# A change to a kernel

A Trainium2 kernel in raw Bass. Each change is traced through the code before it is run; then its result is given, and at the end why.

## The inputs

From the reference program:

~~~python
kernel_name = 'mk_conv_attn_hybrid_d4_conv_nchw1024_r4_a5df83'
~~~

The reference program's inputs, by name, type and shape:

~~~text
x: float32 [4, 256, 16, 16]
L0_conv_w1: float32 [64, 256, 1, 1]
L0_conv_gn1_scale: float32 [64]
L0_conv_gn1_bias: float32 [64]
L0_conv_w_off: float32 [27, 64, 3, 3]
L0_conv_b_off: float32 [27]
L0_conv_w2: float32 [64, 64, 3, 3]
L0_conv_gn2_scale: float32 [64]
L0_conv_gn2_bias: float32 [64]
L0_conv_w3: float32 [256, 64, 1, 1]
L0_conv_gn3_scale: float32 [256]
L0_conv_gn3_bias: float32 [256]
L1_conv_in_proj_w: float32 [768, 256]
L1_conv_in_proj_b: float32 [768]
L1_conv_dw_w: float32 [256, 1, 3]
L1_conv_dw_b: float32 [256]
L1_conv_dbc_w: float32 [34, 256]
L1_conv_dbc_b: float32 [34]
L1_conv_A_log: float32 [2, 8]
L1_conv_Dparam: float32 [2]
L1_conv_mobius: float32 [2, 4]
L1_conv_out_proj_w: float32 [256, 256]
L1_conv_out_proj_b: float32 [256]
L2_attn_w_qkv: float32 [256, 768]
L2_attn_w_proj: float32 [256, 256]
L2_attn_b_proj: float32 [256]
L2_ffn_gate_w: float32 [8, 256]
L2_ffn_w1: float32 [8, 512, 256]
L2_ffn_w2: float32 [8, 256, 512]
L2_ffn_w3: float32 [8, 512, 256]
L3_attn_Wq: float32 [256, 256]
L3_attn_Wk: float32 [256, 256]
L3_attn_Wv: float32 [256, 256]
L3_attn_Wo: float32 [256, 256]
L3_attn_bo: float32 [256]
L3_ffn_Wg: float32 [256, 8]
L3_ffn_W1: float32 [8, 256, 1024]
L3_ffn_W2: float32 [8, 256, 1024]
L3_ffn_W3: float32 [8, 1024, 256]
~~~

## The kernel

This version passes the check below. Parts that the changes do not touch are left out, as marked.

~~~python
from contextlib import ExitStack
import numpy as np
import concourse.bass as bass
from concourse import mybir
F32 = mybir.dt.float32
BF16 = mybir.dt.bfloat16
I32 = mybir.dt.int32
U32 = mybir.dt.uint32
ACT = mybir.ActivationFunctionType
ALU = mybir.AluOpType
AX_X = mybir.AxisListType.X
P = 128
B, C, HW = 4, 256, 16
N = HW * HW
TOK = B * N
CT = C // P
NT = N // P
TT = TOK // P
# ... lines 19 to 23 left out
E = 8
HALF = P // 2
MAXBLK = ((2 * TOK + E * (HALF - 1)) // HALF + 1) // 2
# ... lines 27 to 36 left out
        self.scale = sb(f"{name}_scale", [parts, cols])
# ... lines 38 to 107 left out
        self.before = take(NT, N)
        self.iota = take(N)
        self.cplx = take(6, N + NT)
        self.value = take(HEADS, N + NT)
# ... lines 112 to 117 left out
        self.s_rank = sem("rank_steps")
        self.s_order = sem("order_ready")
        self.steps = 0
# ... lines 121 to 128 left out
    def step(self, dve, ins):
        self.steps += 1
        ins.then_inc(self.s_mob, 1)
        dve.wait_ge(self.s_mob, self.steps)
# ... lines 133 to 184 left out
def deformable_conv(nc, sem, sbuf, psum, k):
    with ExitStack() as ctx:
        def sb(name, shape, dt=F32):
            return ctx.enter_context(nc.sbuf_tensor(name, shape, dt))
# ... lines 189 to 215 left out
        s_x = sem("x_loaded")
        s_w1 = sem("w1_loaded")
        s_w = sem("l0_weights_loaded")
# ... lines 219 to 244 left out
        GROUP = 2
# ... lines 246 to 272 left out
        def _(dve):
# ... lines 274 to 294 left out
            for b in range(B):
                shape = [P, NT * 2 * TAPS, HW]
                tiles = slice(NT * b, NT * b + NT)
# ... lines 298 to 300 left out
            def mask_hats(b):
                tiles = slice(NT * b, NT * b + NT)
# ... lines 303 to 349 left out
            xs = x[:].rearrange("p t b n -> p (t b) n")
# ... lines 351 to 365 left out
        def _(act):
# ... lines 367 to 391 left out
            for b in range(B):
                for j in range(BANKS):
# ... lines 394 to 396 left out
                    if J % 2 == 0:
                        act.wait_ge(s_tr, J + 1)
                        act.activation(weights_t[:, b, GROUP * j:GROUP * j + GROUP, :].rearrange("p a n -> p (a n)"),
                                       psum[:, J % 4, :], ACT.Copy).then_inc(s_ea, 1)
            g2.deviation(act)
            act.wait_ge(g2.s_affine, g2.READY)
            for i in range(B // 2):
                act.activation(r2[:, i, :], deformed[:, i, :], ACT.Relu,
                               bias=g2.shift[:, i:i + 1], scale=g2.scale[:, i:i + 1]).then_inc(s_r2, 1)
# ... lines 406 to 413 left out
            for i in range(1, CT * B, 2):
                act.activation(k.h[:].rearrange("p t b n -> p (t b) n")[:, i, :],
                               k.x1[:].rearrange("p t b n -> p (t b) n")[:, i, :], ACT.Identity,
                               bias=g4.shift[:, i:i + 1], scale=g4.scale[:, i:i + 1]).then_inc(s_h1, 1)
        @block.tensor
        def _(pe):
            pe.wait_ge(s_w1, 16)
            pe.wait_ge(s_x, 16)
# ... lines 422 to 427 left out
            pe.wait_ge(s_w, LOADED)
# ... lines 429 to 489 left out
def selective_scan(nc, sem, sbuf, psum, k):
# ... lines 491 to 493 left out
    with ExitStack() as ctx:
        def sb(name, shape, dt=F32):
            return ctx.enter_context(nc.sbuf_tensor(name, shape, dt))
# ... lines 497 to 506 left out
        xs = sb("xs", [P, CT, B, N + 2])
# ... lines 508 to 529 left out
        s_w = sem("l1_weights_loaded")
# ... lines 531 to 536 left out
        s_xt = sem("xf_transposed")
# ... lines 538 to 577 left out
        def _(sp):
            for dst, src in ((w_in, k.dram["w_in"]), (b_in, k.dram["b_in"]), (dw, k.dram["dw"])):
                sp.dma_start(dst[:], src).then_inc(s_w_in, 16)
            for dst, src in ((w_dbc, k.dram["w_dbc"]), (b_dbc, k.dram["b_dbc"]), (a_log, k.dram["a_log"]), (d_skip, k.dram["d_skip"]),
                             (w_out, k.dram["w_out"]), (b_out, k.dram["b_out"]), (select, k.dram["select"])):
                sp.dma_start(dst[:], src).then_inc(s_w, 16)
# ... lines 584 to 587 left out
        def _(pool):
            pool.memset(xs[:, :, :, 0:1], 0.0).then_inc(s_zero, 1)
            pool.memset(xs[:, :, :, N + 1:N + 2], 0.0).then_inc(s_zero, 1)
# ... lines 591 to 606 left out
        def _(dve):
# ... lines 608 to 611 left out
            for t in range(CT):
                dve.wait_ge(s_silu, t + 1)
                dve.wait_ge(s_zero, 2)
                dve.tensor_scalar(conv[:, t], xs[:, t, :, 0:N], dw[:, t, 0:1], dw[:, t, 3:4], ALU.mult, ALU.add).then_inc(s_cv, 1)
# ... lines 616 to 623 left out
            dve.wait_ge(s_w, LOADED)
            dve.tensor_tensor(dbc[:].rearrange("p t h j -> p t (h j)"), psum[:, 6, 0:TT * W].rearrange("p (t w) -> p t w", w=W),
                              b_dbc[:].unsqueeze(1).broadcast_to([P, TT, W]), ALU.add).then_inc(s_so, 1)
# ... lines 627 to 631 left out
            dve.tensor_scalar(soft[:, U1], soft[:, U1], 1.0, None, ALU.subtract).then_inc(s_so, 1)
# ... lines 633 to 636 left out
            dve.reciprocal(soft[:, TMP], soft[:, AB]).then_inc(s_so, 1)
            dve.wait_ge(s_so, 6)
            dve.tensor_tensor(soft[:, LN], soft[:, LN], soft[:, TMP], ALU.mult).then_inc(s_so, 1)
            dve.scalar_tensor_tensor(soft[:, EX], soft[:, U1], 0.0, soft[:, EX], ALU.is_equal, ALU.mult).then_inc(s_so, 1)
# ... lines 641 to 657 left out
            for h in range(HEADS):
# ... lines 659 to 662 left out
                dve.tensor_tensor(rest[:], permuted, parts[:, h, :], ALU.subtract).then_inc(s_rest, 1)
                dve.wait_ge(s_mid, h + 1)
                dve.tensor_tensor(parts[2 * QROWS:3 * QROWS, h, :], rest[2 * QROWS:3 * QROWS], parts[2 * QROWS:3 * QROWS, h, :],
                                  ALU.subtract).then_inc(s_parts, 1)
# ... lines 667 to 698 left out
            def add_bias(i):
# ... lines 700 to 702 left out
                dve.tensor_tensor(silu_out[:, i % DEEP, :].rearrange("p (a c) -> p a c", a=2),
                                  psum[:, i, :].rearrange("p (a c) -> p a c", a=2),
                                  b_out[:].unsqueeze(1).broadcast_to([P, 2, C]), ALU.add).then_inc(s_ob, 1)
# ... lines 706 to 715 left out
        def scanned(act, pair):
            h, half = pair // 2, pair % 2
            act.wait_ge(s_acc, S * (pair + 1))
            act.activation(y_scan[:, h, BANK * half:BANK * half + BANK], psum[:, 6 + pair % 2, :],
                           ACT.Copy).then_inc(s_ys, 1)
        @block.scalar
        def _(act):
# ... lines 723 to 739 left out
            act.wait_ge(s_w, LOADED)
            act.activation(a_neg[:], a_log[:], ACT.Exp).then_inc(s_sa, 1)
            act.wait_ge(s_ab, 1)
            act.activation(soft[:, EX], soft[:, AB], ACT.Exp, scale=-1.0).then_inc(s_sa, 1)
            for i in range(TT // 2):
                act.wait_ge(s_xt, i + 1)
                act.activation(xf_t[:, 2 * i:2 * i + 2, :].rearrange("p a n -> p (a n)"), psum[:, i, :], ACT.Copy).then_inc(s_xto, 1)
# ... lines 747 to 749 left out
            act.activation(rows[:, :, :, 0, 0:S], rows[:, :, :, 0, 0:S], ACT.Exp, scale=-1.0).then_inc(s_sa, 1)
            for i in range(2 * CT, 3 * CT):
                silu_in(i)
            def take_channels(h):
                act.wait_ge(s_xp, h + 1)
                act.activation(x_perm[:, h, :], psum[:, 4 + 2 * h:6 + 2 * h, :].rearrange("p a n -> p (a n)"),
                               ACT.Copy).then_inc(s_xpo, 1)
            for h in range(HEADS):
                act.wait_ge(s_rp, h + 1)
                act.activation(parts[:, h, :], psum[0:3 * QROWS, 2 * h:2 * h + 2, :].rearrange("p a n -> p (a n)"),
                               ACT.Copy).then_inc(s_hi, 1)
# ... lines 761 to 764 left out
                act.activation(parts[2 * QROWS:3 * QROWS, h, :], rest[2 * QROWS:3 * QROWS], ACT.Copy).then_inc(s_mid, 1)
            take_channels(HEADS - 1)
            for i in range(STEPS):
# ... lines 768 to 770 left out
                act.activation(dtb[:, i % DEEP, :], psum[:, 2 + i % 2, :], ACT.Copy).then_inc(s_dtb, 1)
# ... lines 772 to 776 left out
            for i in range(TT // 2):
                act.wait_ge(s_yt, i + 1)
                act.activation(y_t[:, 2 * i:2 * i + 2, :].rearrange("p a n -> p (a n)"), psum[:, i, :], ACT.Copy).then_inc(s_yto, 1)
# ... lines 780 to 783 left out
        def _(pe):
# ... lines 785 to 803 left out
            pe.wait_ge(s_w, LOADED)
# ... lines 805 to 811 left out
            for i in range(TT // 2):
# ... lines 813 to 816 left out
                last.then_inc(s_xt, 1)
# ... lines 818 to 904 left out
class LayerNorm:
# ... lines 906 to 918 left out
        for T in (2 * i, 2 * i + 1):
            dve.bn_stats(self.raw[:, T, :], t[:, T, :]).then_inc(self.s_raw, 1)
        for T in (2 * i, 2 * i + 1):
# ... lines 922 to 931 left out
    def normalise(self, dve, t, out, i):
        dve.wait_ge(self.s_sd, i + 1)
        dve.reciprocal(self.rstd[:, 2 * i:2 * i + 2], self.sd[:, 2 * i:2 * i + 2]).then_inc(self.s_rstd, 1)
        dve.wait_ge(self.s_rstd, i + 1)
        for T in (2 * i, 2 * i + 1):
            dve.tensor_scalar(out[:, T, :], t[:, T, :], self.moments[:, T, 0:1], self.rstd[:, T:T + 1],
                              ALU.subtract, ALU.mult).then_inc(self.s_out, 1)
# ... lines 939 to 944 left out
def square_identity(pe, k, bank, times):
    for _ in range(times):
        pe.matmul(bank[:, 0:P], k.ident_sb[:], k.ident_sb[:], start=True, stop=True)
# ... lines 948 to 950 left out
GROUP = 8
GROUPS = B * AH // GROUP
SLOTS_G = 4
# ... lines 954 to 971 left out
def attention(nc, sem, sbuf, psum, k, w, causal, tag, prefetch):
    with ExitStack() as ctx:
        def sb(name, shape, dt=F32):
            return ctx.enter_context(nc.sbuf_tensor(f"{tag}_{name}", shape, dt))
        def sm(name):
            return sem(f"{tag}_{name}")
# ... lines 978 to 983 left out
        h_t = k.x1[:].rearrange("p t b n -> p t (b n)")
# ... lines 985 to 999 left out
        s_w = sm("weights_loaded")
        s_ones = sm("constants_set")
        s_ones_rows = sm("ones_rows_loaded")
        s_ht = sm("h_transposed")
        s_hto = sm("h_t_out")
        s_qk = sm("qk_projected")
        s_hi = sm("high_part")
        s_r = sm("remainder")
# ... lines 1008 to 1032 left out
        UNITS = GROUP // 2
# ... lines 1034 to 1044 left out
        def _(sp):
            for dst, src in ((wqkv, w["wqkv"]), (w_proj, w["w_proj"]), (b_proj, w["b_proj"])):
                sp.dma_start(dst[:], src).then_inc(s_w, 16)
            if causal:
                sp.dma_start(later[:], k.dram["later"]).then_inc(s_w, 16)
# ... lines 1050 to 1056 left out
            for g in range(SLOTS_G):
                b, t = image_and_half(g)
                for which in range(2):
                    for part, done in enumerate((s_hi, s_mid, s_lo)):
                        sp.wait_ge(done, 2 * t + which + 1)
                        for c, combo in enumerate(COMBOS):
                            if combo[which] == part:
                                sp.dma_start((stack_q, stack_k)[which][c:STACK:len(COMBOS), g],
                                             parts[:, t, which, part, N * b:N * b + N]).then_inc(s_first[g], 16)
# ... lines 1066 to 1072 left out
        def _(pool):
            pool.memset(values[:, :, :, HD:], 1.0).then_inc(s_ones, 1)
            pool.wait_ge(s_ones, 1)
            pool.wait_ge(s_w, 16 * WEIGHTS)
            pool.wait_ge(ln.s_out, TT)
            pool.tensor_tensor(k.t[:], k.t[:], b_proj[:].unsqueeze(1).broadcast_to([P, TT, C]), ALU.add).then_inc(s_bias, 1)
# ... lines 1079 to 1099 left out
        def _(dve):
            ln.image_by_image(dve, k.t, normed)
            def take_rest(i):
                dve.wait_ge(s_hi, i + 1)
                dve.tensor_tensor(rest[:, i % 2, 0:BANK], psum[:, split_bank(i), :], part_of(i, 0), ALU.subtract).then_inc(s_r, 1)
            def take_low(i):
                dve.wait_ge(s_mid, i + 1)
                dve.tensor_tensor(part_of(i, 2), rest[:, i % 2, 0:BANK], part_of(i, 1), ALU.subtract).then_inc(s_lo, 1)
# ... lines 1108 to 1110 left out
            def take_max(i):
# ... lines 1112 to 1121 left out
                dve.tensor_reduce(maxima[:, g, :, h], psum[:, i % 2, :].rearrange("p (t m) -> p t m", t=NT),
                                  AX_X, ALU.max).then_inc(s_mx, 1)
            def negate(g):
                dve.wait_ge(s_nh, g + 1)
                dve.scalar_tensor_tensor(negated[:, g % SLOTS_G, 1, :], psum[0:GROUP, 0, 0:N], -1.0,
                                         negated[:, g % SLOTS_G, 0, :], ALU.mult, ALU.subtract).then_inc(s_nl, 1)
            def divide(g):
                turned = psum[:, 6 + g % 2, :].rearrange("p (a h d) -> p a h d", a=NT, h=GROUP)
                dve.wait_ge(s_ct, g + 1)
                dve.reciprocal(inverse[:, g % 2], turned[:, :, :, HD]).then_inc(s_inv, 1)
                dve.wait_ge(s_inv, g + 1)
                dve.tensor_tensor(ctx_t[:, g % 2].rearrange("p a (h d) -> p a h d", d=HD), turned[:, :, :, 0:HD],
                                  inverse[:, g % 2].unsqueeze(3).broadcast_to([P, NT, GROUP, HD]), ALU.mult).then_inc(s_div, 1)
# ... lines 1135 to 1140 left out
            if causal:
                dve.wait_ge(s_w, 16 * WEIGHTS)
# ... lines 1143 to 1165 left out
        def _(act):
            ln.deviation(act)
            def take_turned(i):
                act.wait_ge(s_ht, i + 1)
                act.activation(h_t[:, :, N * i:N * i + N], psum[:, 4 + i, :].rearrange("p (t n) -> p t n", t=CT),
                               ACT.Copy).then_inc(s_hto, 1)
            def split(i):
                act.wait_ge(s_qk, i + 1)
                act.activation(part_of(i, 0), psum[:, split_bank(i), :], ACT.Copy).then_inc(s_hi, 1)
                act.wait_ge(s_r, i + 1)
                act.activation(part_of(i, 1), rest[:, i % 2, 0:BANK], ACT.Copy).then_inc(s_mid, 1)
            def take_values(i):
                act.wait_ge(s_v, i + 1)
                act.activation(values[:, 2 * i:2 * i + 2, :, 0:HD],
                               psum[:, 4 + i, :].rearrange("p (a h d) -> p a h d", a=2, h=AH), ACT.Copy).then_inc(s_vo, 1)
# ... lines 1181 to 1192 left out
            def negate(g):
                act.wait_ge(s_mt, g + 1)
                act.activation(negated[:, g % SLOTS_G, 0, :], psum[0:GROUP, 0, 0:N], ACT.Copy, scale=-1.0).then_inc(s_nh, 1)
            def take_contexts(g):
                act.wait_ge(s_av, QUADS * (g + 1))
                act.activation(raw[:, g % 2, :], psum[:, 6 + g % 2, :], ACT.Copy).then_inc(s_raw, 1)
            def take_back(g):
                b, half = image_and_half(g)
                act.wait_ge(s_cb, g + 1)
                act.activation(ctxn[:, b % 2, half, :], psum[:, 6 + g % 2, 0:N], ACT.Copy).then_inc(s_cn, 1)
# ... lines 1203 to 1205 left out
            for g in range(GROUPS):
                for unit in range(UNITS):
# ... lines 1208 to 1213 left out
                    act.activation(exponentials(i)[:, :, 0:WIDTH], psum[:, 2 + 2 * (i % 2):4 + 2 * (i % 2), 0:WIDTH],
                                   ACT.Exp, scale=HD ** -0.5).then_inc(s_ex, 1)
# ... lines 1216 to 1222 left out
        def _(pe):
            def turn_image(i):
                pe.wait_ge(ln.s_out, 2 * i + 2)
                for t in range(CT):
                    for a in range(2):
                        last = pe.transpose(psum[:, 4 + i, N * t + P * a:N * t + P * a + P],
                                            normed[:, 2 * i + a, P * t:P * t + P], k.ident_sb[:])
                last.then_inc(s_ht, 1)
            def project_part(i):
                half, t_out, which = i // (2 * CT), i // 2 % CT, i % 2
                column = C * which + P * t_out
                if i >= 4:
                    pe.wait_ge(s_r, i - 1)
# ... lines 1236 to 1250 left out
            pe.wait_ge(s_w, 16 * WEIGHTS)
            pe.wait_ge(s_hto, 2)
# ... lines 1253 to 1260 left out
            pe.wait_ge(s_hto, 4)
            for i in range(SPLITS // 2, SPLITS_BEFORE):
                project_part(i)
            pe.wait_ge(s_r, 2)
            free_of_maxima = (-1, 0)
            def scores_for_max(i):
                g, h = i // GROUP, i % GROUP
                slot = g % SLOTS_G
                if h == 0:
                    if g < SLOTS_G:
                        pe.wait_ge(s_first[g], 16 * 2 * len(COMBOS))
                    else:
                        pe.wait_ge(s_st[slot], 16 * 2 * len(COMBOS))
# ... lines 1274 to 1283 left out
            def turn_maxima(g, taken):
                nonlocal free_of_maxima
                free_of_maxima = (taken, g + 1)
                pe.wait_ge(s_mx, taken)
# ... lines 1288 to 1290 left out
            def scores_less_max(i):
                g, unit = i // UNITS, i % UNITS
                slot = g % SLOTS_G
# ... lines 1294 to 1353 left out
            pe.wait_ge(s_r, SPLITS)
# ... lines 1355 to 1378 left out
CHUNK_COLS = 2 * CT * CHUNK + CHUNK // P * C
RING_CHUNKS = 8
SCAN_CHUNKS = 5
ATTENTION_CHUNKS = 6
PAIRED = (MAXBLK + 1) // 2 * 2
HALVES = TOK // HALF
def above_zero(count):
    return not isinstance(count, int) or count > 0
def load_chunk(sp, k, weights, chunks, n, loaded):
    place = CHUNK_COLS * (n % RING_CHUNKS)
    column = CHUNK_COLS * (n % chunks)
    sp.dma_start(k.ring[:, place:place + CHUNK_COLS], weights[n // chunks, :, column:column + CHUNK_COLS]).then_inc(loaded[n % chunks], 16)
def experts_ffn(nc, sem, sbuf, psum, k, w, chunks, s_loaded, tag, finish=None):
    RING_EXPERTS = RING_CHUNKS // chunks
    with ExitStack() as ctx:
        def sb(name, shape, dt=F32):
            return ctx.enter_context(nc.sbuf_tensor(f"{tag}_{name}", shape, dt))
        def sm(name):
            return sem(f"{tag}_{name}")
        gate_w = sb("gate_w", [P, CT, E])
        iota_e = sb("iota_e", [P, E])
        iota_b = sb("iota_b", [P, 2 * PAIRED])
        steps = sb("steps", [P, HALVES])
# ... lines 1402 to 1408 stand in the diff
        chosen = sb("chosen", [P, 2, TT, E])
        either = sb("either", [P, TT, E], BF16)
        share = sb("share", [P, 4, TT])
        count = sb("count", [P, E])
        over = sb("over", [P, E, HALVES])
# ... lines 1414 to 1433 stand in the diff
        past = sb("past", [P, 2 * PAIRED, E])
        expert = sb("expert", [P, 3, 2 * PAIRED])
        table = sb("table", [P, 2, PAIRED, 2], I32)
        w_up = sb("w_up", [P, 2, 2 * CT * CHUNK])
        w_down = sb("w_down", [P, 2, CHUNK // P * C])
        free_at = sb("free_at", [P, E], I32)
        from_now = sb("from_now", [P, 2], U32)
        to_now = sb("to_now", [P, 2], U32)
        xs = sb("xs", [P, 2, C])
# ... lines 1443 to 1446 left out
        y = sb("y", [P, 2, C])
        got = k.ring[:, 0:2 * TT * C].rearrange("p (t k c) -> p t k c", t=TT, k=2)
        ln = LayerNorm(f"{tag}_ln", sb, sem, 1e-5)
        s_w = sm("weights_loaded")
        s_ht = sm("h_transposed")
# ... lines 1452 to 1464 stand in the diff
        s_tn = sm("to_now_set")
        s_x = [sm("x_loaded_even"), sm("x_loaded_odd")]
        s_xt = sm("x_transposed")
        s_xto = sm("x_t_out")
# ... lines 1469 to 1477 left out
        s_yd = [sm("y_stored_even"), sm("y_stored_odd")]
        s_got = [sm(f"results_gathered_{i}") for i in range(4)]
        s_t = sm("tokens_updated")
        s_ft = sm("final_transposed")
# ... lines 1482 to 1487 stand in the diff
        @block.sync
        def _(sp):
            for dst, src in ((gate_w, w["gate"]), (iota_e, k.dram["iota_e"]), (iota_b, k.dram["iota_b"]), (steps, k.dram["steps"]),
                             (earlier, k.dram["earlier"]), (edges, k.dram["edges"]), (iota_p, k.dram["iota_p"]),
                             (labels, k.dram["labels"]), (own_slot, k.dram["own_slot"])):
                sp.dma_start(dst[:], src).then_inc(s_w, 16)
# ... lines 1494 to 1496 left out
            for c in range(2):
                sp.dma_start(k.rows_in[0:2 * TOK].rearrange("(t k p) c -> k p t c", k=2, p=P)[c], normed).then_inc(s_nd, 16)
# ... lines 1499 to 1510 left out
            if finish is not None:
                for i in range(TT // 2):
                    sp.wait_ge(s_fo, i + 1)
                    sp.dma_start(finish[i], k.x1[:, :, i, :]).then_inc(s_st, 16)
                sp.wait_ge(s_st, 16 * TT // 2)
        @block.gpsimd
# ... lines 1517 to 1533 stand in the diff
                                        ).then_inc(s_x[odd], 16)
            def store_y(j, odd):
                pool.wait_ge(s_y, j + 1)
                pool.tensor_copy(to_now[:, odd:odd + 1], to_row[:, bass.ds(j, 1)]).then_inc(s_tn, 1)
                pool.wait_ge(s_tn, j + 1)
# ... lines 1539 to 1548 stand in the diff
                    if more:
                        load_x(j + 3, 1 - odd, j + 2)
                    store_y(j - 1, 1 - odd)
            turn(0)
            with pool.Fori(1, PAIRS - 1) as i:
                turn(i)
            turn(PAIRS - 1, more=False)
            turn(PAIRS, more=False)
# ... lines 1557 to 1625 stand in the diff
            step(dve.tensor_reduce(expert[:, 0, :], past[:], AX_X, ALU.add))
            step(dve.tensor_scalar(expert[:, 0, :], expert[:, 0, :], float(E - 1), None, ALU.min))
            step(dve.tensor_scalar(expert[:, 1, :], expert[:, 0, :], float(RING_EXPERTS), float(-RING_EXPERTS),
                                   ALU.is_ge, ALU.mult))
            step(dve.tensor_tensor(expert[:, 1, :], expert[:, 0, :], expert[:, 1, :], ALU.add))
            for turn in range(2, (E - 1) // RING_EXPERTS + 1):
                step(dve.tensor_scalar(expert[:, 2, :], expert[:, 0, :], float(turn * RING_EXPERTS),
                                       float(-RING_EXPERTS), ALU.is_ge, ALU.mult))
                step(dve.tensor_tensor(expert[:, 1, :], expert[:, 1, :], expert[:, 2, :], ALU.add))
            step(dve.tensor_scalar(table[:, 0].rearrange("p j l -> p (j l)"), expert[:, 1, :], float(chunks * CHUNK_COLS), None, ALU.mult))
# ... lines 1636 to 1641 stand in the diff
                dve.tensor_tensor(gated[:, b, :], silu[:, b, :], psum[:, 2 * b + 1, :], ALU.mult).then_inc(s_g, 1)
            def take_x(j, b):
                dve.wait_ge(s_xt, j + 1)
                dve.tensor_copy(x_t[:, b].rearrange("p t n -> p (t n)"), psum[:, X_BANK, 0:C]).then_inc(s_xto, 1)
            def copy_down(j, c, b):
                at = dve.value_load(table[0:1, 0, bass.ds(j, 1), 1:2], min_val=0, max_val=(RING_EXPERTS - 1) * chunks * CHUNK_COLS)
# ... lines 1648 to 1653 left out
                dve.tensor_copy(w_down[:, b, :], k.ring[:, bass.ds(at + start, CHUNK // P * C)]).then_inc(s_wd, 1)
# ... lines 1655 to 1690 left out
            for i in range(TT // 2):
                dve.wait_ge(s_got[i], 16)
                for c in range(2):
                    for a in range(2):
                        T = 2 * i + a
                        if c:
                            dve.wait_ge(s_t, 4 * i + a + 1)
                        dve.scalar_tensor_tensor(k.t[:, T, :], got[:, T, c, :], share[:, 2 + c, T:T + 1], k.t[:, T, :],
                                                 ALU.mult, ALU.add).then_inc(s_t, 1)
# ... lines 1700 to 1712 stand in the diff
            def take_gated(q, b):
                act.wait_ge(s_gt, q + 1)
                act.activation(gated_t[:, b, :], psum[:, G_BANK + b, :], ACT.Copy).then_inc(s_gto, 1)
            def second_expert(j):
                act.wait_ge(s_table, 1)
                loads = act.value_load(table[0:1, 1, bass.ds(j, 1), 1:2], min_val=16, max_val=16 * E)
                at = act.value_load(table[0:1, 0, bass.ds(j, 1), 1:2], min_val=0,
                                    max_val=(RING_EXPERTS - 1) * chunks * CHUNK_COLS)
                return loads, at
            def copy_up(second, c, side, b):
# ... lines 1723 to 1727 left out
                act.activation(w_up[:, b, CT * CHUNK * side:CT * CHUNK * (side + 1)],
                               k.ring[:, bass.ds(at + start, CT * CHUNK)], ACT.Copy).then_inc(s_wu, 1)
# ... lines 1730 to 1743 left out
            def block_step(i, odd, more=True):
# ... lines 1745 to 1758 left out
                else:
# ... lines 1760 to 1764 left out
                    if more:
                        copy_up(second, 0, 1, 1 - odd)
# ... lines 1767 to 1771 left out
            block_step(PAIRS, 1, more=False)
            take_gated(chunks * MAXBLK - 1, 1)
            if finish is not None:
                for i in range(TT // 2):
                    act.wait_ge(s_ft, i + 1)
# ... lines 1777 to 1814 stand in the diff
                pe.wait_ge(s_x[b], loads)
                if above_zero(j):
                    pe.wait_ge(s_xto, j)
                for t in range(CT):
                    last = pe.transpose(psum[:, X_BANK, P * t:P * t + P], xs[:, b, P * t:P * t + P], k.ident_sb[:])
                last.then_inc(s_xt, 1)
            def up(q, xb, b, at, c):
                for side in range(2):
                    pe.wait_ge(s_wu, 2 * q + side + 1)
                    for t in range(CT):
                        start = CHUNK * (CT * side + t)
                        pe.matmul(psum[0:HALF, 2 * b + side, :], x_t[:, xb, t, 0:HALF],
# ... lines 1827 to 1849 left out
            pe.wait_ge(s_slot, 1)
# ... lines 1851 to 1901 left out
def _host_arrays(inputs):
# ... lines 1903 to 1905 left out
    def tiles(m, rows=P):
        return np.ascontiguousarray(m.reshape((m.shape[0] // rows, rows) + m.shape[1:]).swapaxes(0, 1))
    def per_image(v):
        return np.repeat(v[..., None], B, axis=-1)
# ... lines 1910 to 1956 left out
    a["a3_wqkv"] = tiles(dims_outermost(np.concatenate([f["L3_attn_" + n] for n in ("Wq", "Wk", "Wv")], 1)))
    a["a3_w_proj"] = tiles(f["L3_attn_Wo"])
    a["a3_b_proj"] = np.tile(f["L3_attn_bo"].reshape(1, C), (P, 1))
    def experts(first, second, last):
        def cols(m, c, part):
            m = m[:, :, CHUNK * c:CHUNK * c + CHUNK] if part < 2 else m[:, CHUNK * c:CHUNK * c + CHUNK, :]
            return m.reshape(E, m.shape[1] // P, P, m.shape[2]).transpose(0, 2, 1, 3).reshape(E, P, -1)
        chunks = first.shape[2] // CHUNK
        return np.concatenate([cols(m, c, part) for c in range(chunks) for part, m in enumerate((first, second, last))], -1)
    a["f2_gate"] = tiles(f["L2_ffn_gate_w"].T)
    a["f2_experts"] = experts(*(f["L2_ffn_" + n].transpose(0, 2, 1) for n in ("w1", "w3", "w2")))
    a["f3_gate"] = tiles(f["L3_ffn_Wg"])
# ... lines 1969 to 1981 stand in the diff
    a["select"] = np.repeat((rows % 32 == np.arange(3 * S))[:, :, None], P, 2).astype(bf16)
    return {n: np.ascontiguousarray(m) for n, m in a.items()}
def build(nc, k, out):
    with ExitStack() as ctx:
        def sem(name):
            return ctx.enter_context(nc.semaphore(name))
        def sb(name, shape, dt=F32):
            return ctx.enter_context(nc.sbuf_tensor(name, shape, dt))
        psum = ctx.enter_context(nc.psum_tensor("psum", [P, 8, BANK], F32))
# ... lines 1991 to 1999 left out
        k.rows_in = nc.dram_tensor("rows_in", (2 * TOK, C), F32, kind="Internal").ap()
# ... lines 2001 to 2047 left out
~~~

## The check

Each version is built for the chip and then run in the instruction-level simulator with its race detector on. The run must end, and the outputs must be finite and agree with the reference within bounds. A version can fail by a data race, a semaphore race, a deadlock, NaN or inf, wrong values, a read of memory that it has not written, or a refusal by the build. The simulator fills memory that was never written with NaN and refuses most reads of bytes that still belong to an earlier tile.

## Change 1, to the kernel above

~~~diff
--- before.py
+++ after.py
@@ -1402,7 +1402,6 @@
         earlier = sb("earlier", [P, 2, P], BF16)
         h_t = k.x1[:].rearrange("p t b n -> p t (b n)")
         normed = k.h[:].rearrange("p t b n -> p (t b n)").rearrange("p (t c) -> p t c", c=C)
-        logits = sb("logits", [P, TT, E])
         top = sb("top", [P, TT, E])
         top_at = sb("top_at", [P, TT, E], U32)
         choice = sb("choice", [P, TT, 2])
@@ -1414,20 +1413,19 @@
         blocks = sb("blocks", [P, E])
         block_end = sb("block_end", [P, E])
         unit = sb("unit", [P, E])
-        base = sb("base", [P, E])
+        earlier_blocks = sb("earlier_blocks", [P, E])
         place = sb("place", [P, TT, E])
         taken = sb("taken", [P, 2, TT, E])
-        slot = sb("slot", [P, 2, TT])
-        edges = sb("edges", [P, PAIRED + 1])
+        slot = sb("slot", [P, 2, TT], I32)
+        edges = sb("edges", [P, PAIRED])
         iota_p = sb("iota_p", [P, P])
-        labels = sb("labels", [P, 2, TT, 2])
-        behind = sb("behind", [P, 2, TT, PAIRED + 1])
+        labels = sb("labels", [P, 2 * TT + 1])
+        block_of = sb("block_of", [P, 2, TT])
         in_block = sb("in_block", [P, 2, TT, PAIRED])
-        at_row = sb("at_row", [P, 2, TT])
+        at_row = sb("at_row", [P, 2, TT], I32)
         row_hot = sb("row_hot", [P, 2, TT, P], BF16)
-        label_hot = sb("label_hot", [P, 2, TT, 2, PAIRED], BF16)
+        label_hot = sb("label_hot", [P, 2, 2, TT, PAIRED], BF16)
         unused = sb("unused", [P, PAIRED])
-        number = sb("number", [P, PAIRED])
         own_slot = sb("own_slot", [P, PAIRED])
         from_row = sb("from_row", [P, PAIRED], U32)
         to_row = sb("to_row", [P, PAIRED], U32)
@@ -1452,13 +1450,18 @@
         s_hto = sm("h_t_out")
         s_lg = sm("logits")
         s_r = sm("router_steps")
+        s_gap = sm("second_logit_below_first")
         s_exp = sm("router_exp")
-        s_rank = sm("ranks_and_counts")
+        s_either = sm("chosen_experts")
+        s_count = sm("counts")
+        s_rank = sm("ranks")
         s_blk = sm("one_hot_blocks")
         s_hot = sm("one_hot_rows")
-        s_lab = sm("labels_by_block")
+        s_tile = sm("tile_labels_by_block")
+        s_own = sm("row_labels_by_block")
         s_turn = sm("slots_turned_around")
-        s_slot = sm("slots_ready")
+        s_slot = sm("rows_to_gather_ready")
+        s_to = sm("rows_to_store_ready")
         s_table = sm("table_ready")
         s_nd = sm("rows_in_dram")
         s_fn = sm("from_now_set")
@@ -1482,6 +1485,7 @@
         s_fo = sm("final_out")
         s_st = sm("output_stored")
         X_BANK, Y_BANK, G_BANK = 7, 6, 4
+        LOGITS_BANK = 4
         block = ctx.enter_context(nc.Block())
         PAIRS = MAXBLK // 2 - 1
         assert MAXBLK % 2 == 0
@@ -1517,17 +1521,14 @@
         def _(pool):
             pool.wait_ge(s_w, 16 * 9)
             pool.wait_ge(s_blk, 1)
-            for c in range(2):
-                for value in range(2):
-                    pool.tensor_tensor(label_hot[:, c, :, value, :], in_block[:, c],
-                                       labels[:, c, :, value].unsqueeze(2).broadcast_to([P, TT, PAIRED]), ALU.mult).then_inc(s_lab, 1)
+            pool.tensor_tensor(label_hot[:, 0].rearrange("p c t b -> p (c t) b"), in_block[:].rearrange("p c t b -> p (c t) b"),
+                               labels[:, 0:2 * TT].unsqueeze(2).broadcast_to([P, 2 * TT, PAIRED]), ALU.mult).then_inc(s_tile, 1)
             pool.wait_ge(s_slot, 1)
             pool.wait_ge(s_nd, 32)
-            def load_x(j, odd, turned=None):
-                if turned is not None:
-                    pool.wait_ge(s_xt, turned)
+            def load_x(j, odd, turned):
+                pool.wait_ge(s_xt, turned)
                 pool.tensor_copy(from_now[:, odd:odd + 1], from_row[:, bass.ds(j, 1)]).then_inc(s_fn, 1)
-                pool.wait_ge(s_fn, j + 1)
+                pool.wait_ge(s_fn, j - 1)
                 pool.nop(nofuse=True)
                 pool.indirect_dma_start(out=xs[:, odd, :], out_offset=None, in_=k.rows_in,
                                         in_offset=bass.IndirectOffsetOnAxis(ap=from_now[:, odd:odd + 1], axis=0)
@@ -1539,10 +1540,12 @@
                 pool.nop(nofuse=True)
                 pool.indirect_dma_start(out=k.rows_out, out_offset=bass.IndirectOffsetOnAxis(ap=to_now[:, odd:odd + 1], axis=0),
                                         in_=y[:, odd, :], in_offset=None).then_inc(s_yd[odd], 16)
-            load_x(0, 0)
-            load_x(1, 1)
+            for j in range(2):
+                pool.indirect_dma_start(out=xs[:, j, :], out_offset=None, in_=k.rows_in,
+                                        in_offset=bass.IndirectOffsetOnAxis(ap=from_row[:, j:j + 1], axis=0)).then_inc(s_x[j], 16)
             for j in (2, 3):
                 load_x(j, j % 2, j - 1)
+            pool.wait_ge(s_to, 1)
             def turn(i, more=True):
                 for odd in (1, 0):
                     j = 2 * i + (1 if odd else 2)
@@ -1557,69 +1560,59 @@
         @block.vector
         def _(dve):
             ln.image_by_image(dve, k.t, normed)
-            for i in range(1, TT // 2, 2):
-                dve.wait_ge(s_ht, i + 1)
-                dve.tensor_copy(h_t[:, :, N * i:N * i + N], psum[:, i, :].rearrange("p (t n) -> p t n", t=CT)).then_inc(s_hto, 1)
             n = 0
             def step(ins):
                 nonlocal n
                 n += 1
                 ins.then_inc(s_r, 1)
                 dve.wait_ge(s_r, n)
-            dve.wait_ge(s_lg, 1)
-            step(dve.tensor_copy(logits[:].rearrange("p t e -> p (t e)"), psum[:, 4, 0:TT * E]))
-            for T in range(TT):
-                last = dve.max(top[:, T, :], logits[:, T, :])
-            step(last)
-            for T in range(TT):
-                last = dve.max_index(top_at[:, T, :], top[:, T, :], logits[:, T, :])
-            step(last)
-            step(dve.tensor_tensor(share[:, 0, :], top[:, :, 1], top[:, :, 0], ALU.subtract))
+            dve.memset(unit[:], 1.0).then_inc(s_r, 1)
+            n += 1
+            for i in range(TT // 2):
+                dve.wait_ge(s_lg, i + 1)
+                logits = psum[:, LOGITS_BANK + i, 0:2 * E].rearrange("p (a e) -> p a e", a=2)
+                for a in range(2):
+                    last = dve.max(top[:, 2 * i + a, :], logits[:, a, :])
+                step(last)
+                for a in range(2):
+                    last = dve.max_index(top_at[:, 2 * i + a, :], top[:, 2 * i + a, :], logits[:, a, :])
+                last.then_inc(s_r, 1)
+                n += 1
+            dve.wait_ge(s_r, n)
             step(dve.tensor_copy(choice[:], top_at[:, :, 0:2]))
-            every = [P, TT, E]
-            for c in range(2):
-                step(dve.tensor_tensor(chosen[:, c], iota_e[:].unsqueeze(1).broadcast_to(every),
-                                       choice[:, :, c].unsqueeze(2).broadcast_to(every), ALU.is_equal))
-            step(dve.tensor_tensor(either[:], chosen[:, 0], chosen[:, 1], ALU.add))
-            dve.wait_ge(s_exp, 1)
-            step(dve.tensor_scalar(share[:, 1, :], share[:, 0, :], 1.0, None, ALU.add))
-            step(dve.reciprocal(share[:, 2, :], share[:, 1, :]))
-            step(dve.tensor_tensor(share[:, 3, :], share[:, 0, :], share[:, 2, :], ALU.mult))
-            dve.wait_ge(s_rank, 1)
-            step(dve.tensor_copy(count[:], psum[:, 6, 0:E]))
+            every, both = [P, TT, E], [P, 2, TT, E]
+            step(dve.tensor_tensor(chosen[:], iota_e[:].unsqueeze(1).unsqueeze(1).broadcast_to(both),
+                                   choice[:].rearrange("p t c -> p c t").unsqueeze(3).broadcast_to(both), ALU.is_equal))
+            dve.tensor_tensor(either[:], chosen[:, 0], chosen[:, 1], ALU.add).then_inc(s_either, 1)
+            dve.tensor_tensor(share[:, 0, :], top[:, :, 1], top[:, :, 0], ALU.subtract).then_inc(s_gap, 1)
+            dve.wait_ge(s_w, 16 * 9)
+            dve.wait_ge(s_count, 1)
             wide = [P, E, HALVES]
-            step(dve.tensor_tensor(over[:], count[:].unsqueeze(2).broadcast_to(wide),
+            step(dve.tensor_tensor(over[:], psum[:, 6, 0:E].unsqueeze(2).broadcast_to(wide),
                                    steps[:].unsqueeze(1).broadcast_to(wide), ALU.is_gt))
             step(dve.tensor_reduce(blocks[:], over[:], AX_X, ALU.add))
-            step(dve.tensor_scalar(blocks[:], blocks[:], 1.0, None, ALU.max))
-            step(dve.memset(unit[:], 1.0))
             step(dve.tensor_tensor_scan(block_end[:], unit[:], blocks[:], 0.0, ALU.mult, ALU.add))
-            step(dve.tensor_tensor(base[:], block_end[:], blocks[:], ALU.subtract))
-            step(dve.tensor_scalar(base[:], base[:], float(HALF), None, ALU.mult))
-            step(dve.tensor_tensor(place[:], psum[:, 5, 0:TT * E].rearrange("p (t e) -> p t e", t=TT),
-                                   base[:].unsqueeze(1).broadcast_to(every), ALU.add))
-            for c in range(2):
-                step(dve.tensor_tensor(taken[:, c], place[:], chosen[:, c], ALU.mult))
+            step(dve.tensor_tensor(earlier_blocks[:], block_end[:], blocks[:], ALU.subtract))
+            dve.wait_ge(s_rank, 1)
+            step(dve.scalar_tensor_tensor(place[:], earlier_blocks[:].unsqueeze(1).broadcast_to(every), float(HALF),
+                                          psum[:, 5, 0:TT * E].rearrange("p (t e) -> p t e", t=TT), ALU.mult, ALU.add))
+            step(dve.tensor_tensor(taken[:], place[:].unsqueeze(1).broadcast_to(both), chosen[:], ALU.mult))
             step(dve.tensor_reduce(slot[:].rearrange("p c t -> p (c t)"), taken[:].rearrange("p c t e -> p (c t) e"),
                                    AX_X, ALU.add))
-            dve.wait_ge(s_w, 16 * 9)
-            flat = "p c t b -> p (c t) b"
-            many = slot[:].rearrange("p c t -> p (c t)").unsqueeze(2)
-            step(dve.tensor_tensor(behind[:].rearrange(flat), many.broadcast_to([P, 2 * TT, PAIRED + 1]),
-                                   edges[:].unsqueeze(1).broadcast_to([P, 2 * TT, PAIRED + 1]), ALU.is_ge))
-            dve.tensor_tensor(in_block[:], behind[:, :, :, 0:PAIRED], behind[:, :, :, 1:], ALU.subtract).then_inc(s_blk, 1)
-            step(dve.tensor_reduce(at_row[:].rearrange("p c t -> p (c t)"), behind[:, :, :, 1:].rearrange(flat), AX_X, ALU.add))
-            step(dve.scalar_tensor_tensor(at_row[:], at_row[:], float(-P), slot[:], ALU.mult, ALU.add))
+            step(dve.tensor_scalar(at_row[:], slot[:], P - 1, None, ALU.bitwise_and))
+            step(dve.tensor_tensor(block_of[:], slot[:], at_row[:], ALU.subtract))
+            many = [P, 2 * TT, PAIRED]
+            dve.tensor_tensor(in_block[:].rearrange("p c t b -> p (c t) b"),
+                              block_of[:].rearrange("p c t -> p (c t)").unsqueeze(2).broadcast_to(many),
+                              edges[:].unsqueeze(1).broadcast_to(many), ALU.is_equal).then_inc(s_blk, 1)
             for c in range(2):
-                dve.tensor_tensor(row_hot[:, c], iota_p[:].unsqueeze(1).broadcast_to([P, TT, P]),
-                                  at_row[:, c].unsqueeze(2).broadcast_to([P, TT, P]), ALU.is_equal).then_inc(s_hot, 1)
+                for part in range(2):
+                    tiles = slice(TT // 2 * part, TT // 2 * part + TT // 2)
+                    dve.tensor_tensor(row_hot[:, c, tiles], iota_p[:].unsqueeze(1).broadcast_to([P, TT // 2, P]),
+                                      at_row[:, c, tiles].unsqueeze(2).broadcast_to([P, TT // 2, P]), ALU.is_equal).then_inc(s_hot, 1)
             dve.wait_ge(s_turn, 1)
-            tile_of, token_of = psum[:, 7, 0:PAIRED], psum[:, 7, PAIRED:2 * PAIRED]
-            step(dve.tensor_copy(number[:], token_of))
-            step(dve.scalar_tensor_tensor(unused[:], tile_of, 1.0, own_slot[:], ALU.is_lt, ALU.mult))
-            step(dve.scalar_tensor_tensor(number[:], tile_of, float(P), number[:], ALU.mult, ALU.add))
-            step(dve.tensor_scalar(from_row[:], number[:], float(-P), 0.0, ALU.add, ALU.max))
-            dve.scalar_tensor_tensor(to_row[:], number[:], float(-P), unused[:], ALU.add, ALU.add).then_inc(s_slot, 1)
+            number = psum[:, 7, 0:PAIRED]
+            dve.tensor_scalar(from_row[:], number, float(-P), 0.0, ALU.add, ALU.max).then_inc(s_slot, 1)
             wide = [P, 2 * PAIRED, E]
             step(dve.tensor_tensor(past[:], block_end[:].unsqueeze(1).broadcast_to(wide),
                                    iota_b[:].unsqueeze(2).broadcast_to(wide), ALU.is_le))
@@ -1636,6 +1629,12 @@
             step(dve.tensor_scalar(expert[:, 2, :], expert[:, 0, :], 1.0, float(RING_EXPERTS), ALU.add, ALU.max))
             step(dve.tensor_scalar(table[:, 1].rearrange("p j l -> p (j l)"), expert[:, 2, :], 16.0, None, ALU.mult))
             dve.tensor_copy(free_at[:], block_end[:]).then_inc(s_table, 1)
+            step(dve.scalar_tensor_tensor(unused[:], number, float(P), own_slot[:], ALU.is_lt, ALU.mult))
+            dve.scalar_tensor_tensor(to_row[:], number, float(-P), unused[:], ALU.add, ALU.add).then_inc(s_to, 1)
+            dve.wait_ge(s_exp, 1)
+            step(dve.tensor_scalar(share[:, 1, :], share[:, 0, :], 1.0, None, ALU.add))
+            step(dve.reciprocal(share[:, 2, :], share[:, 1, :]))
+            step(dve.tensor_tensor(share[:, 3, :], share[:, 0, :], share[:, 2, :], ALU.mult))
             def gate(q, b):
                 dve.wait_ge(s_up, 2 * q + 2)
                 dve.wait_ge(s_si, q + 1)
@@ -1700,13 +1699,17 @@
         @block.scalar
         def _(act):
             ln.deviation(act)
-            for i in range(0, TT // 2, 2):
+            for i in range(TT // 2):
                 act.wait_ge(s_ht, i + 1)
                 act.activation(h_t[:, :, N * i:N * i + N], psum[:, i, :].rearrange("p (t n) -> p t n", t=CT),
                                ACT.Copy).then_inc(s_hto, 1)
-            act.wait_ge(s_r, 4)
+            act.wait_ge(s_gap, 1)
             act.activation(share[:, 0, :], share[:, 0, :], ACT.Exp).then_inc(s_exp, 1)
             act.activation(silu[:, 0, 0:1], k.ident_sb[:, 0:1], ACT.Silu)
+            act.wait_ge(s_w, 16 * 9)
+            act.wait_ge(s_blk, 1)
+            act.activation(label_hot[:, 1].rearrange("p c t b -> p (c t b)"), in_block[:].rearrange("p c t b -> p (c t b)"),
+                           ACT.Copy, scale=labels[:, 2 * TT:2 * TT + 1]).then_inc(s_own, 1)
             def silu_of(q, b):
                 act.wait_ge(s_up, 2 * q + 1)
                 act.activation(silu[:, b, :], psum[:, 2 * b, :], ACT.Silu).then_inc(s_si, 1)
@@ -1777,38 +1780,51 @@
                     act.activation(k.x1[:, :, i, :], psum[:, i, :].rearrange("p (t n) -> p t n", t=CT), ACT.Copy).then_inc(s_fo, 1)
         @block.tensor
         def _(pe):
-            square_identity(pe, k, psum[:, 7, :], 9)
-            for i in range(TT // 2):
-                if i:
-                    square_identity(pe, k, psum[:, 7, :], 3)
+            def turn_image(i):
                 pe.wait_ge(ln.s_out, 2 * i + 2)
                 for t in range(CT):
                     for a in range(2):
                         last = pe.transpose(psum[:, i, N * t + P * a:N * t + P * a + P],
                                             normed[:, 2 * i + a, P * t:P * t + P], k.ident_sb[:])
                 last.then_inc(s_ht, 1)
+            def gate_logits(i):
+                pe.wait_ge(s_hto, i + 1)
+                for a in range(2):
+                    T = 2 * i + a
+                    for t in range(CT):
+                        last = pe.matmul(psum[:, LOGITS_BANK + i, E * a:E * a + E], h_t[:, t, P * T:P * T + P], gate_w[:, t, :],
+                                         start=(t == 0), stop=(t == CT - 1))
+                last.then_inc(s_lg, 1)
+            square_identity(pe, k, psum[:, 3, :], 9)
+            turn_image(0)
+            square_identity(pe, k, psum[:, 3, :], 3)
+            turn_image(1)
             pe.wait_ge(s_w, 16 * 9)
-            pe.wait_ge(s_hto, TT // 2)
+            gate_logits(0)
+            turn_image(2)
+            gate_logits(1)
+            turn_image(3)
+            gate_logits(2)
+            gate_logits(3)
+            pe.wait_ge(s_either, 1)
             for T in range(TT):
-                for t in range(CT):
-                    last = pe.matmul(psum[:, 4, E * T:E * T + E], h_t[:, t, P * T:P * T + P], gate_w[:, t, :],
-                                     start=(t == 0), stop=(t == CT - 1))
-            last.then_inc(s_lg, 1)
-            pe.wait_ge(s_r, 8)
+                last = pe.matmul(psum[:, 6, 0:E], earlier[:, 1, :], either[:, T, :], start=(T == 0), stop=(T == TT - 1))
+            last.then_inc(s_count, 1)
             ranks = psum[:, 5, 0:TT * E]
             pe.matmul(ranks, earlier[:, 0, :], either[:].rearrange("p t e -> p (t e)"), start=True, stop=False)
             for T in range(TT - 1):
-                pe.matmul(ranks[:, E * (T + 1):].rearrange("p (t e) -> p t e", e=E), earlier[:, 1, :],
-                          either[:, T:T + 1, :].broadcast_to([P, TT - 1 - T, E]), start=False, stop=(T == TT - 2))
-            for T in range(TT):
-                last = pe.matmul(psum[:, 6, 0:E], earlier[:, 1, :], either[:, T, :], start=(T == 0), stop=(T == TT - 1))
+                last = pe.matmul(ranks[:, E * (T + 1):].rearrange("p (t e) -> p t e", e=E), earlier[:, 1, :],
+                                 either[:, T:T + 1, :].broadcast_to([P, TT - 1 - T, E]), start=False, stop=(T == TT - 2))
             last.then_inc(s_rank, 1)
+            pe.wait_ge(s_own, 1)
+            pe.wait_ge(s_tile, 1)
             for c in range(2):
-                pe.wait_ge(s_hot, c + 1)
-                pe.wait_ge(s_lab, 2 * (c + 1))
                 for T in range(TT):
-                    last = pe.matmul(psum[:, 7, 0:2 * PAIRED], row_hot[:, c, T, :], label_hot[:, c, T].rearrange("p l b -> p (l b)"),
-                                     start=(c == 0 and T == 0), stop=(c == 1 and T == TT - 1))
+                    if T % (TT // 2) == 0:
+                        pe.wait_ge(s_hot, 2 * c + T // (TT // 2) + 1)
+                    for value in range(2):
+                        last = pe.matmul(psum[:, 7, 0:PAIRED], row_hot[:, c, T, :], label_hot[:, value, c, T],
+                                         start=(c == 0 and T == 0 and value == 0), stop=(c == 1 and T == TT - 1 and value == 1))
             last.then_inc(s_turn, 1)
             pe.wait_ge(s_table, 1)
             def turn_x(j, b, loads):
@@ -1969,13 +1985,12 @@
     a["f3_experts"] = experts(*(f["L3_ffn_" + n] for n in ("W1", "W2", "W3")))
     a["iota_e"] = np.tile(np.arange(E, dtype=np.float32), (P, 1))
     a["iota_b"] = np.tile(np.arange(2 * PAIRED, dtype=np.float32), (P, 1))
-    a["edges"] = np.tile(np.arange(0, (PAIRED + 1) * P, P, dtype=np.float32), (P, 1))
+    a["edges"] = np.tile(np.arange(0, PAIRED * P, P, dtype=np.float32), (P, 1))
     a["iota_p"] = np.tile(np.arange(P, dtype=np.float32), (P, 1))
     tile_and_choice = 1 + 2 * np.arange(TT)[None, :] + np.arange(2)[:, None]
-    a["labels"] = np.stack([np.tile(tile_and_choice, (P, 1, 1)), np.tile(np.arange(P)[:, None, None], (1, 2, TT))],
-                           -1).astype(np.float32)
+    a["labels"] = np.concatenate([np.tile(P * tile_and_choice.reshape(1, -1), (P, 1)), np.arange(P)[:, None]], 1).astype(np.float32)
     a["own_slot"] = (2 * TOK + P + np.arange(PAIRED * P).reshape(PAIRED, P).T).astype(np.float32)
-    a["steps"] = np.tile(np.arange(0, TOK, HALF, dtype=np.float32), (P, 1))
+    a["steps"] = np.tile(np.concatenate([[-1.0], np.arange(HALF, TOK, HALF)]).astype(np.float32), (P, 1))
     a["earlier"] = np.stack([order[:, None] < order[None, :], np.ones((P, P))], 1).astype(bf16)
     a["ones16"] = np.ones((MAXROWS, SLOTS_G * GROUP * N)).astype(bf16)
     rows = np.arange(96)[:, None]
~~~

### Trace

1. The diff, in order.
- Tiles: `logits`, `base`, `behind` and `number` go. `earlier_blocks` and `block_of` arrive. `slot` and `at_row` become I32, `edges` loses a column, `labels` becomes [P, 17], `label_hot` becomes [P, 2, 2, TT, PAIRED].
- Semaphores: `s_gap`, `s_either`, `s_count`, `s_tile`, `s_own` and `s_to` are new, `s_lab` goes. `LOGITS_BANK = 4`.
- Pool: one label product instead of four, the first two gathers read `from_row` directly, `load_x` counts from j = 2, and `s_to` is awaited before `turn`.
- Vector: logits are read from banks 4..7 per image. Slots come by bit mask. Bank 7 is read by `from_row` early and by `unused`/`to_row` after `s_table`. Shares come last.
- Scalar: takes all four turned images, waits on `s_gap`, and makes `label_hot[:, 1]`.
- Tensor: pipelined turns and logits, counts before ranks, 32 label matmuls into bank 7.
- Host: `edges`, `labels`, `steps`.

2. Constants. TT = 8, HALF = 64, MAXBLK = (2552//64 + 1)//2 = 20, PAIRED = 20, HALVES = 16. `steps` is one value plus arange(64, 1024, 64), which has 15, so 16. The first value, -1, is always exceeded, giving at least one block per expert, which replaces the removed max with 1. `labels` has 16 + 1 columns. `edges` has 20. SBUF use shrinks for the large tile (`behind`, 1344 bytes), so no sum is needed.

3. Are the labels exact in BF16? Value 0 is 128·k with k from 1 to 16, and value 1 is 0..127; both fit in 8 significant bits. The sum for a used slot is 128(1 + 2T + c) + p. Subtracting 128 gives the row in the "(t k p)" order of `rows_in`. Column order is (c t) on both sides. An empty slot gives 0, and `number < 128` holds exactly then, as the smallest used number is 128. Values close.

4. Slot arithmetic. `place` = 64·earlier_blocks + rank, below 2560. `at_row` = slot & 127, with int32 in and out; the Trainium skill gives raw-bit AND as exact, with an immediate as a raw pattern ("DVE: scalar operands, raw-bit mode…"). The immediate is written as the integer `P - 1`. `block_of` = slot - at_row is a multiple of 128 and meets one of `edges`. How the builder encodes the immediate, and whether it objects to an int32 reduce output, is not printed; a small refusal risk stays open.

5. Counter `s_r` on Vector. The memset makes n = 1. At i = 0, `step(last)` waits for 2 and `max_index` makes 3. At i = 1 these are 4 and 5, at i = 3 they are 8 and 9. `dve.wait_ge(s_r, n)` waits for 9 before `choice` is read. The old readers (`act.wait_ge(s_r, 4)`, `pe.wait_ge(s_r, 8)`) are both replaced, by `s_gap` and `s_either`. `unit` is covered by the same waits before the scan.

6. Logits banks. PE writes bank 4+i and increments `s_lg`; Vector reads at `s_lg >= i + 1`, while PE writes only other banks. Could counts in bank 6 meet the read of image 2's logits? `s_either` follows `wait_ge(s_r, 9)`, after all logits reads, and PE waits for it. Bank 5 for ranks is covered too. In `gate_logits`, the second group's start clears bits over the bank, but the a = 0 group is already complete. Vector reads bank 6 (`over`) while PE fills bank 5: different banks. `place` reads bank 5 only after `s_rank`.

7. Turned images. `square_identity` writes bank 3 before `turn_image(3)`, same engine and without a reader in this block. Scalar takes images in order, so `s_hto >= i + 1` now names image i. `h_t` is taken whole for every i. Closed.

8. Label products. Pool writes `label_hot[:, 0]` from SBUF after `s_blk`, and Scalar writes `label_hot[:, 1]` with a [P, 1] scale after `s_w` and `s_blk`. PE waits for `s_own` and `s_tile` before any label matmul. `s_hot` reaches 4; waits are 1, 2 for c = 0 and 3, 4 for c = 1. The chain starts once and stops once. Closed.

9. Pool counts. `load_x(2, …)` waits for `s_fn >= 1` and `load_x(3, …)` for 2. In `turn`, `load_x(j + 3, …)` is the (j+2)th copy and waits for j + 2. The two direct gathers follow `s_slot >= 1` and `s_nd >= 32`. `to_row` is read after `s_to`. Closed.

10. Shares. `share[:, 0]` is written with `s_gap`, changed by Scalar in place with `s_exp`, and read after `wait_ge(s_exp, 1)`. Scalar does not wait on anything that follows it on Vector, so there is no cycle.

11. Bank 7 after the label chain. PE's chain ends with `last.then_inc(s_turn, 1)`. Vector then reads it as `number = psum[:, 7, 0:PAIRED]` in three instructions: `from_row` (increments `s_slot`), then, after the table work and `dve.tensor_copy(free_at[:], block_end[:]).then_inc(s_table, 1)`, also `unused` and `to_row` (increments `s_to`). Who writes bank 7 next? `X_BANK` is 7, and `turn_x` does `pe.transpose(psum[:, X_BANK, P * t:P * t + P], …)`, columns 0..255, over the very columns 0..19 being read. What holds the first one back? PE has `pe.wait_ge(s_table, 1)`, `pe.wait_ge(s_slot, 1)` and, inside, `pe.wait_ge(s_x[b], loads)`; at j = 0, `above_zero(j)` is false, so there is no `s_xto` wait.

12. Does any of these imply the `to_row` read? `s_slot` comes from `from_row`. `s_table` comes before `unused`. `s_x[0]` comes from the direct gather, which Pool issues before `pool.wait_ge(s_to, 1)`. None follows `s_to`, and PE never waits for it in the printed lines. Before the change all bank-7 reads preceded the `s_slot` increment, so `pe.wait_ge(s_slot, 1)` covered them; it no longer does. Lines between that wait and the first `turn_x` are left out. A hidden wait on later Vector work, such as `s_wd`, could mask this, but `turn_x` needs only `xs`.

13. Can the two meet in time? After `s_slot`, the gather costs about 2 µs by the Trainium skill's DMA page, while Vector does a 320-element compare, a reduce and several small operations before `s_table`. The lengths are alike, so PE may be released by `s_table` itself, exactly as `unused` starts. The PSUM page says a TensorE write with a VectorE read on one bank and quadrant is a collision. Even with a later gather, nothing orders the accesses.

14. Weighing. The forecast is a data race on PSUM bank 7: Vector's `unused`/`to_row` reads against PE's first `turn_x` transposes, unordered on every schedule by the printed waits. Wrong scatter rows would be a consequence. The encoding question of step 4 ranks below it.

Verdict before the run: it fails with a data race (chance of passing: 8 in 100).

### Result

The version was refused by the build.

~~~text
ValueError: Not accumulating in float32! This might be a precision bug. Fix or silence `with nc.allow_low_precision(reason=...):`
  line 2060, in kernel: build(nc, k, out)
  line 2039, in build: experts_ffn(nc, own, sb, psum, k, f2, 1, k.s_ring2, "f2")
  line 1560, in experts_ffn: @block.vector
  line 1600, in _: step(dve.tensor_reduce(slot[:].rearrange("p c t -> p (c t)"), taken[:].rearrange("p c t e -> p (c t) e"),
~~~

## Trying a fix

Step 4 left open an int32 reduce output: the message refuses `tensor_reduce` into `slot`, now I32. The sum must land in float32 and be converted. Steps 11 and 12 found a second fault behind it: PE's `turn_x` needs `s_to` before overwriting bank 7.

~~~diff
--- before.py
+++ after.py
@@ -1598,6 +1598,7 @@
                                           psum[:, 5, 0:TT * E].rearrange("p (t e) -> p t e", t=TT), ALU.mult, ALU.add))
             step(dve.tensor_tensor(taken[:], place[:].unsqueeze(1).broadcast_to(both), chosen[:], ALU.mult))
-            step(dve.tensor_reduce(slot[:].rearrange("p c t -> p (c t)"), taken[:].rearrange("p c t e -> p (c t) e"),
+            step(dve.tensor_reduce(block_of[:].rearrange("p c t -> p (c t)"), taken[:].rearrange("p c t e -> p (c t) e"),
                                    AX_X, ALU.add))
+            step(dve.tensor_copy(slot[:], block_of[:]))
             step(dve.tensor_scalar(at_row[:], slot[:], P - 1, None, ALU.bitwise_and))
             step(dve.tensor_tensor(block_of[:], slot[:], at_row[:], ALU.subtract))
@@ -1828,4 +1829,5 @@
             last.then_inc(s_turn, 1)
             pe.wait_ge(s_table, 1)
+            pe.wait_ge(s_to, 1)
             def turn_x(j, b, loads):
                 pe.wait_ge(s_x[b], loads)
~~~

`block_of` is float32 and free until `slot` and `at_row` are ready; `step` orders the reduce, the copy and the later overwrite, and slots below 2560 convert exactly. Vector reaches `s_to` after `s_turn` without needing later PE work, so the new wait makes no cycle. Still open are the encoding of the integer mask and the Scalar Copy with a pointer scale, either of which may be refused. Chance of passing: 77 in 100.

The patched version passed the check.

The run confirms the float32 sum with a separate conversion, but not that bank 7 raced: `pe.wait_ge(s_to, 1)` was never tested alone, and the patched version was not run on a chip. The patch cures the refusal and keeps the bit mask. The wait gives up the overlap of the first `turn_x` with `unused` and `to_row`. Moving those two reads ahead of the `s_table` increment would also order them.

## Why change 1 failed

The rule, which comes from the message, is that an additive `tensor_reduce` must accumulate into a float32 tile unless `nc.allow_low_precision` surrounds it. The old kernel had the same reduction with an F32 `slot`, and that dtype protected it. For bank 7, a TensorE write must be ordered after the last VectorE read of what it overwrites; all those reads used to precede the `s_slot` increment.

The trace in hindsight. Step 4 touched the cause. It noted "an int32 reduce output" and then left it as "a small refusal risk". Step 14 ranked only "the encoding question of step 4" and dropped the reduction. The check names "a refusal by the build" among the ways to fail, and `slot` going to I32 under `ALU.add` was printed. A refusal by the build also comes before any race in the simulator, so it belonged first. The other half of that doubt was empty: the patched version keeps `P - 1` with `ALU.bitwise_and` into the I32 `at_row`.

The bank 7 fault of steps 11 to 13 was never seen in a run. The failing version was not built into a program, and the patched version adds the wait for `s_to` in the same try. By the printed waits the fault stands, but a left-out line could still have masked it.

To carry over. When a change turns a tile from float32 to an integer dtype, look for an additive `tensor_reduce` that writes the tile, because the build refuses one that does not accumulate in float32 unless `nc.allow_low_precision` surrounds it. Weigh such a refusal before any race, since it is met first.
